# A change to a kernel

A Trainium2 kernel in raw Bass. Each change is traced through the code before it is run; then its result is given, and at the end why.

## The inputs

From the reference program:

~~~python
kernel_name = 'mk_adj_ffn_d1_adj_r2_be3e5a'
~~~

The reference program's inputs, by name, type and shape:

~~~text
x: float32 [3327, 256]
adj: float32 [3327, 3327]
L0_gnn_Wks: float32 [8, 256, 64]
L0_gnn_Wqs: float32 [8, 256, 64]
L0_gnn_Wvs: float32 [8, 256, 64]
L0_gnn_Wo: float32 [8, 64, 256]
L0_ffn_gw1: float32 [256, 128]
L0_ffn_gb1: float32 [128]
L0_ffn_gw2: float32 [128, 8]
L0_ffn_gb2: float32 [8]
L0_ffn_we1: float32 [8, 256, 512]
L0_ffn_be1: float32 [8, 512]
L0_ffn_we2: float32 [8, 512, 256]
L0_ffn_be2: float32 [8, 256]
~~~

## The kernel

This version passes the check below. Parts that the changes do not touch are left out, as marked.

~~~python
from contextlib import ExitStack
import concourse.bass as bass
from concourse import mybir
F32 = mybir.dt.float32
F16 = mybir.dt.float16
BF16 = mybir.dt.bfloat16
I32 = mybir.dt.int32
ALU = mybir.AluOpType
ACT = mybir.ActivationFunctionType
AX = mybir.AxisListType.X
P = 128
NODES = 3327
TILES = -(-NODES // P)
CHUNKS = TILES // 2
N = TILES * P
C = 2 * P
D = 256
KT = D // P
H, DK = 8, 64
# ... lines 20 to 23 left out
E, HID = 8, 512
MT = HID // P
TOP = 2
BIG = -(-(TOP * N - E) // C) + E
BLOCKS = 2 * BIG
# ... lines 29 to 31 left out
TABLES = sum(TABLE.values())
AT = H * DK // P
HI, LO = 0, 1
# ... lines 35 to 44 stand in the diff
assert sum(GROUPS) == TILES and NG % 2 == 0
MAXCOLS = 512
MAXBLOCKS = -(-N // MAXCOLS)
PIECE = 2 * N // H
WITH_GROUP = {6: (2, range(0, 1)), 7: (2, range(1, 3)), 8: (2, range(3, 5)), 1: (1, range(5, 7)),
# ... lines 50 to 55 left out
def by_twos(eng, body):
    for two in range(CHUNKS // 2):
# ... lines 58 to 69 stand in the diff
        s, work, stats = self.s, self.work[:, :, tiles], self.stats[:, tiles]
        v.wait_ge(s["stats"], tiles.stop)
        m0, q0, m1, q1 = (stats[:, :, i] for i in (1, 2, 4, 5))
        v.tensor_tensor(work[:, 1, :], m0, m1, ALU.add).then_inc(s["chain"], 1)
        v.tensor_tensor(work[:, 2, :], m0, m1, ALU.subtract).then_inc(s["chain"], 1)
        v.tensor_tensor(work[:, 3, :], q0, q1, ALU.add).then_inc(s["chain"], 1)
        v.wait_ge(s["chain"], n * 12 + 3)
        v.tensor_scalar(self.moments[:, tiles], work[:, 1, :], 0.5, None, ALU.mult).then_inc(s["chain"], 1)
        v.tensor_tensor(work[:, 4, :], work[:, 2, :], work[:, 2, :], ALU.mult).then_inc(s["chain"], 1)
        v.tensor_scalar(work[:, 0, :], work[:, 3, :], 1.0 / D, EPS, ALU.mult, ALU.add).then_inc(s["chain"], 1)
        v.wait_ge(s["chain"], n * 12 + 6)
        v.tensor_scalar(work[:, 1, :], work[:, 4, :], 0.25, None, ALU.mult).then_inc(s["chain"], 1)
        v.wait_ge(s["chain"], n * 12 + 7)
        v.tensor_tensor(work[:, 0, :], work[:, 0, :], work[:, 1, :], ALU.add).then_inc(s["moments"], 1)
    def reciprocal_deviation(self, v, n, tiles):
        s, work = self.s, self.work[:, :, tiles]
        v.wait_ge(s["std"], n + 1)
        v.reciprocal(work[:, 1, :], self.std[:, tiles]).then_inc(s["chain"], 1)
        v.wait_ge(s["chain"], n * 12 + 8)
        v.tensor_tensor(work[:, 2, :], work[:, 0, :], work[:, 1, :], ALU.mult).then_inc(s["chain"], 1)
        v.wait_ge(s["chain"], n * 12 + 9)
        v.tensor_tensor(work[:, 3, :], work[:, 2, :], work[:, 1, :], ALU.mult).then_inc(s["chain"], 1)
        v.wait_ge(s["chain"], n * 12 + 10)
        v.tensor_scalar(work[:, 4, :], work[:, 3, :], -0.5, 1.5, ALU.mult, ALU.add).then_inc(s["chain"], 1)
        v.wait_ge(s["chain"], n * 12 + 11)
        v.tensor_tensor(self.rstd[:, tiles], work[:, 4, :], work[:, 1, :], ALU.mult).then_inc(s["chain"], 1)
        v.wait_ge(s["chain"], n * 12 + 12)
    def deviation(self, a, n, tiles):
        a.wait_ge(self.s["moments"], n + 1)
        a.activation(self.std[:, tiles], self.work[:, 0, tiles], ACT.Sqrt).then_inc(self.s["std"], 1)
    def centre(self, v, c, i):
        v.wait_ge(self.s["xl"], c + 1)
        for u in range(2):
            v.tensor_scalar(self.xn[:, i, u, :], self.src[:, c * 2 + u, :], self.moments[:, bass.ds(c * 2 + u, 1)],
                            self.rstd[:, bass.ds(c * 2 + u, 1)], ALU.subtract, ALU.mult).then_inc(self.s["xn"], 1)
# ... lines 105 to 111 stand in the diff
        v.wait_ge(self.s["xh"], c + 1)
        v.tensor_tensor(self.xl[:, r], self.xn[:, i], self.xh[:, r], ALU.subtract).then_inc(self.s["xl"], 1)
    def turn(self, sp, c, i):
        r = c % self.buffers
        sp.wait_ge(self.s["xl"], c + 3)
        sp.dma_start_transpose(self.xT[:, bass.ds(c * 2, 2)].rearrange("p t a k n -> p (t a k) n"),
# ... lines 118 to 133 stand in the diff
        n = c + ahead
        use(c, c % 2, [lambda part=part: part(n, n % 2) for part in prepare] if n < CHUNKS else [])
def project(nc, x, adj, w_qk, w_v, eye, q_dram, K, K2, V, spare):
    with ExitStack() as ctx:
        def sb(name, shape, dt):
            return ctx.enter_context(nc.sbuf_tensor(name, shape, dt))
        def ps(name, shape, dt):
            return ctx.enter_context(nc.psum_tensor(name, shape, dt))
        def sem(name):
            return ctx.enter_context(nc.semaphore(name))
        x_all = spare[:, :].rearrange("p (t d) -> p t d", t=TILES)
        flat = K[:, :, :].rearrange("p h n -> p (h n)").bitcast(F32)
# ... lines 146 to 149 left out
        stats = sb("stats", [P, TILES, 6], F32)
        moments = sb("moments", [P, TILES], F32)
        std = sb("std", [P, TILES], F32)
        rstd = sb("rstd", [P, TILES], F32)
        work = sb("work", [P, 5, TILES], F32)
        xn = sb("xn", [P, 2, 2, D], F32)
        rows = sb("rows", [P, 2, 2, 2, D], F16)
        xT = sb("xT", [P, TILES, 2, KT, P], F16)
# ... lines 158 to 160 left out
        norm = {k: sem("norm_" + k) for k in ("stats", "moments", "chain", "std", "xn", "xh", "xl")}
        turned_in = [sem("norm_turned0"), sem("norm_turned1")]
        w_loaded, consts, split_in, adj_in = sem("w_loaded"), sem("consts"), sem("split_in"), sem("adj_in")
# ... lines 164 to 167 left out
        stored = [[sem(f"{what}_stored{half}") for what in ("q_hi", "q_lo", "k_hi", "k_lo")] for half in range(2)]
        block = ctx.enter_context(nc.Block())
        normal = Normalise(norm, turned_in, x_all, stats, xT, (xn, rows), (moments, std, rstd, work))
        @block.sync
        def _(sp):
            sp.dma_start(wqk32, w_qk).then_inc(w_loaded, 16)
            sp.dma_start(wv32, w_v).then_inc(w_loaded, 16)
# ... lines 175 to 177 left out
            for half in range(2):
                for done in stored[half]:
                    sp.sem_inc(done, 16)
            def store_chunk(c):
                for half in range(2):
                    pairs, heads = slice(half * 2, half * 2 + 2), slice(half * 4, half * 4 + 4)
                    sp.wait_ge(qk_free, c * PAIRS + half * 2 + 4)
                    for part in (HI, LO):
                        sp.dma_start(q_dram[part, pairs, :, c, :].rearrange("a d n -> d a n"),
                                     qk[0:DK, part, pairs, :]).then_inc(stored[half][part], 16)
                        sp.dma_start(K[part * DK:(part + 1) * DK, heads, bass.ds(c * C, C)],
                                     qk[DK:P, part, pairs, :].rearrange("d p (a n) -> d (p a) n", a=2)).then_inc(stored[half][2 + part], 16)
            normal.begin(sp)
            def load_piece(k):
                sp.dma_start(spare[:, bass.ds(k * PIECE, PIECE)], adj[k]).then_inc(adj_in, 16)
# ... lines 193 to 228 left out
            v.sem_inc(norm["xl"], 2)
# ... lines 230 to 297 left out
def attend(nc, adj, adj_t, eye, q_dram, K, K2, V, spare, att_dram, w_all, w_dram):
    with ExitStack() as ctx:
        def sb(name, shape, dt):
            return ctx.enter_context(nc.sbuf_tensor(name, shape, dt))
        def ps(name, shape, dt):
            return ctx.enter_context(nc.psum_tensor(name, shape, dt))
        def sem(name):
            return ctx.enter_context(nc.semaphore(name))
# ... lines 306 to 330 left out
        turned_in = [sem(f"turned_in{i}") for i in range(H // 2)]
# ... lines 332 to 419 left out
            def low_half(s, group):
                cols, i = GROUPS[group] * C, group % 2
                g.wait_ge(probs_done, s * NG + group + 3)
                g.tensor_tensor(prob_hl[:, i, LO, 0:cols], prob[:, i, 0:cols], prob_hl[:, i, HI, 0:cols],
                                ALU.subtract).then_inc(pool_lo_done, 1)
# ... lines 425 to 472 left out
            def low_half(s, g):
                n = s * NG + g
                cols = GROUPS[g] * C
                v.wait_ge(probs_done, n + 3)
                v.tensor_tensor(prob_hl[:, g % 2, LO, 0:cols], prob[:, g % 2, 0:cols], prob_hl[:, g % 2, HI, 0:cols],
                                ALU.subtract).then_inc(lo_done, 1)
# ... lines 479 to 582 left out
        def _(pe):
# ... lines 584 to 598 left out
            def score(s, u, h, parity, g, i):
# ... lines 600 to 610 left out
                if i == GROUPS[g] - 1:
                    last.then_inc(scores_done, 1)
            def weigh(s, u, h, g, i):
# ... lines 614 to 618 left out
                for tile in range(2):
# ... lines 620 to 622 left out
                    last = pe.matmul(outp[:, u, tile, 0:DK + 1], prob_hl[:, g % 2, LO, at], V[:, t, h, 0:DK + 1],
                                     start=False, stop=(t == TILES - 1), skip_group_check=True)
                if i == GROUPS[g] - 1:
                    last.then_inc(used, 1)
            pe.sem_inc(scores_done, 1)
            pe.sem_inc(used, 2)
# ... lines 629 to 639 left out
            def pair_of_steps(step, c, pair, parity, nxt, last):
# ... lines 641 to 646 left out
                for u in range(2):
                    s, _, h, _ = the_step(u)
                    for g in range(1, NG + 1):
                        ahead, blocks = WITH_GROUP.get(g, (0, ()))
# ... lines 651 to 664 left out
                            if g == 6 and i == 1:
                                max_blocks()
# ... lines 667 to 673 stand in the diff
        def ps(name, shape, dt):
            return ctx.enter_context(nc.psum_tensor(name, shape, dt))
        def sem(name):
            return ctx.enter_context(nc.semaphore(name))
        x1 = sb("x1", [P, TILES, D], F32)
        w1 = sb("w1", [P, 2, E, KT, HID], F16)
# ... lines 680 to 687 stand in the diff
        be2_sb = sb("be2_sb", [P, E, D], F32)
        before_sb = sb("before_sb", [P, E, E], F32)
        stats = sb("stats1", [P, TILES, 6], F32)
        moments = sb("moments1", [P, TILES], F32)
        std = sb("std1", [P, TILES], F32)
        rstd = sb("rstd1", [P, TILES], F32)
        work = sb("work1", [P, 5, TILES], F32)
# ... lines 695 to 701 left out
        rank = sb("rank", [P, TILES, E], F32)
        pick = sb("pick", [P, TILES, E], F32)
        comb = sb("comb", [P, TILES, E], F32)
# ... lines 705 to 711 stand in the diff
        rows = flat[:, 4 * D:(4 + 2 * ROWS) * D].bitcast(F16).rearrange("p (i u a d) -> p i u a d", i=ROWS, u=2, a=2)
        tables = sb("tables", [P, TABLES], F32)
        upper = sb("upper", [P, P], F16)
        ones = sb("ones", [P, P], F16)
        pick16 = sb("pick16", [P, TILES, E], F16)
        picked = sb("picked", [P, TILES, E], F32)
        product = sb("product", [P, TILES, E], F32)
# ... lines 719 to 729 left out
        weight = sb("weight", [P, TOP * TILES], F32)
        weight_hl = sb("weight_hl", [P, 2, TOP * TILES], F16)
        is_block = hid[:, :, :].rearrange("p u n -> p (u n)").bitcast(F16)[:, 0:TOP * TILES * BLOCKS].rearrange(
            "p (j b) -> p j b", b=BLOCKS)
        is_row = above[:, :, :, :, :].rearrange("p a t e f -> p (a t e f)").bitcast(F16).rearrange("p (j m) -> p j m", m=P)
        facts = xT_or_facts[:, 0:TOP * TILES * 4 * BLOCKS].rearrange("p (j a b) -> p j a b", a=4, b=BLOCKS)
        node = sb("node", [P, 3, BLOCKS], F32)
        source_i = sb("source_i", [P, BLOCKS], I32)
        target_i = sb("target_i", [P, BLOCKS], I32)
        block_weight = sb("block_weight", [P, BLOCKS], F32)
# ... lines 740 to 750 left out
        g2 = smallw[:, :, AT * D + KT * P:]
        hid_ps = ps("hid_ps", [P, 2, MT * C], F32)
        proj = ps("proj", [P, 2, 512], F32)
# ... lines 754 to 772 stand in the diff
        taken_in, taken_turned = [sem(f"taken_in{u}") for u in range(TAKEN)], [sem(f"taken_turned{u}") for u in range(2)]
        y_stored = [sem(f"y_stored{u}") for u in range(2)]
        biased_done, summed = sem("biased_done"), sem("summed")
        both, stored = sem("both"), sem("out_stored")
# ... lines 777 to 783 stand in the diff
            return tables[:, first:first + TABLE[name]]
# ... lines 785 to 791 stand in the diff
            blocks(0)
            with engine.Fori(1, BIG // 2 - 1) as two:
                blocks(two * 2)
            blocks(BIG - 2)
        def over_tiles(engine, body):
            for c in range(CHUNKS - 1):
                for u in range(2):
                    body(c * 2 + u, u)
# ... lines 800 to 805 stand in the diff
                sp.dma_start_transpose(attT_in[:, c % TURNED], att_dram[c].rearrange("t p a d -> (t p) (a d)")).then_inc(att_in[c % TURNED], 16)
# ... lines 807 to 819 stand in the diff
                u, slot = n % 2, n % TAKEN
                sp.wait_ge(taken_in[slot], (n // TAKEN + 1) * 32)
# ... lines 822 to 825 left out
            sp.wait_ge(all_stored, 1)
            load_y(sp, 0)
            for c in range(CHUNKS):
                sp.wait_ge(summed, c + 1)
                sp.dma_start(out[c * C:(c + 1) * C].rearrange("(u p) d -> p u d", p=P),
                             x1[:, c * 2:c * 2 + 2, :]).then_inc(stored, 16)
            sp.wait_ge(stored, 16 * CHUNKS)
        @block.gpsimd
        def _(g):
            g.memset(zeros[:, :], 0.0).then_inc(zeroed, 1)
# ... lines 836 to 841 stand in the diff
            def take(n):
                for h in range(2):
                    g.indirect_dma_start(taken[n % TAKEN][:, h, :], None, xn_dram[:, :],
# ... lines 845 to 861 left out
            for u in range(2):
                g.wait_ge(y_stored[u], 16 * BIG)
# ... lines 864 to 871 stand in the diff
                    v.wait_ge(proj_done, t + 1)
# ... lines 873 to 881 stand in the diff
                        ahead[u]()
# ... lines 883 to 889 stand in the diff
                ins.then_inc(chain, 1)
                v.wait_ge(chain, steps[0])
# ... lines 892 to 901 left out
            normal.wait_all(v)
            this = gate[:, :, :].unsqueeze(3).to_broadcast([P, TILES, E, E])
            other = gate[:, :, :].unsqueeze(2).to_broadcast([P, TILES, E, E])
            link(v.tensor_tensor(above[:, 0], other, this, ALU.is_gt))
            link(v.tensor_tensor(above[:, 1], other, this, ALU.is_equal))
# ... lines 907 to 912 stand in the diff
            v.wait_ge(exp_done, 2)
            link(v.tensor_tensor(comb[:, :, :], gate[:, :, :], pick[:, :, :], ALU.mult))
# ... lines 915 to 923 stand in the diff
            link(v.tensor_tensor(blocks_of[:, :, :], nodes.unsqueeze(2).to_broadcast([P, E, CHUNKS]),
                                 table("multiples").unsqueeze(1).to_broadcast([P, E, CHUNKS]), ALU.is_gt))
            link(v.tensor_reduce(blocks, blocks_of[:, :, :], AX, ALU.add))
# ... lines 927 to 933 left out
            v.sem_inc(experts_done, 1)
            link(v.tensor_scalar(first_place, begin, float(C), None, ALU.mult))
            link(v.tensor_tensor(logits[:, :, :], count_ps[:, 0], first_place.unsqueeze(1).to_broadcast([P, TILES, E]), ALU.add))
            for k in range(TOP):
                at = slice(k * TILES, (k + 1) * TILES)
# ... lines 939 to 948 stand in the diff
            link(v.tensor_tensor(column[:, :], place[:, :], row[:, :], ALU.subtract))
            link(v.tensor_scalar(column[:, :], column[:, :], 1.0 / P, None, ALU.mult))
            USES = TOP * TILES
            link(v.tensor_tensor(is_row, row[:, :].unsqueeze(2).to_broadcast([P, USES, P]),
                                 table("rows").unsqueeze(1).to_broadcast([P, USES, P]), ALU.is_equal))
            link(v.tensor_tensor(is_block[:, :, :], column[:, :].unsqueeze(2).to_broadcast([P, USES, BLOCKS]),
                                 table("blocks").unsqueeze(1).to_broadcast([P, USES, BLOCKS]), ALU.is_equal))
# ... lines 956 to 969 stand in the diff
            link(v.tensor_scalar(node[:, 2], table("blocks"), float(P), table("spare"), ALU.mult, ALU.add))
            link(v.tensor_tensor(node[:, 1], node[:, 1], node[:, 2], ALU.mult))
            link(v.tensor_tensor(node[:, 0], node[:, 0], node[:, 1], ALU.add))
            link(v.tensor_scalar(target_i[:, :], node[:, 0], 0.0, TOP * N + BLOCKS * P - 1.0, ALU.max, ALU.min))
            link(v.tensor_scalar(node[:, 1], node[:, 0], N - 0.5, float(-N), ALU.is_gt, ALU.mult))
# ... lines 975 to 980 stand in the diff
            def weigh(n, u, e):
                v.wait_ge(y_done, n + 3)
                v.tensor_tensor(biased[u], y_ps[:, u, :].rearrange("p (h d) -> p h d", h=2),
                                be2_sb[:, e, :].unsqueeze(1).to_broadcast([P, 2, D]), ALU.add).then_inc(biased_done, 1)
# ... lines 985 to 990 left out
            def blocks(n):
                experts = load_experts(v, n, 2)
                for u in range(2):
                    if not isinstance(n, int) or n + u + 1 < BIG:
# ... lines 995 to 1027 stand in the diff
                    part()
                for u in range(2):
# ... lines 1030 to 1047 stand in the diff
                for m in range(MT):
                    ins = a.activation(hid[:, u, m * C:(m + 1) * C], hid_ps[:, u, m * C:(m + 1) * C], ACT.Gelu,
                                       bias=be1_sb[:, e, m:m + 1])
# ... lines 1051 to 1053 left out
                a.activation(hid_hl[:, u, HI, :], hid[:, u, :], ACT.Copy).then_inc(hid_hi, 1)
# ... lines 1055 to 1062 left out
            over_blocks(a, blocks)
            a.wait_ge(all_stored, 1)
            load_y(a, 1)
# ... lines 1066 to 1072 stand in the diff
                if t >= 2:
                    pe.wait_ge(x1_done, t - 1)
                for n, (ap, wp, k) in enumerate((ap, wp, k) for k in range(AT) for ap, wp in TERMS):
                    last = pe.matmul(proj[:, u, 0:D], attT_in[:, c % TURNED, ap * AT + k, u * P:(u + 1) * P], wo[:, wp, k, :],
                                     start=(n == 0), stop=(n == 3 * AT - 1))
                last.then_inc(proj_done, 1)
            def gate_chunk(c, i):
                normal.wait_turned(pe, c, i)
                for u in range(2):
                    for n, (wp, xp, k) in enumerate((wp, xp, k) for k in range(KT) for wp, xp in TERMS):
                        last = pe.matmul(relu_ps[:, u, 0:P], g1[:, wp, k, :], xT[:, c * 2 + u, xp, k, :],
                                         start=(n == 0), stop=(n == 3 * KT - 1))
                    last.then_inc(relu_in, 1)
                for u in range(2):
                    pe.wait_ge(relu_lo, c * 2 + u + 1)
                    for n, (rp, wp) in enumerate(TERMS):
# ... lines 1089 to 1094 stand in the diff
            pe.wait_ge(consts, 1)
            pe.wait_ge(tables_half, 1)
            earlier, in_tile = count_ps[:, 0], count_ps[:, 1]
            pe.matmul(earlier, upper[:, :], pick16[:, :, :], start=True, stop=False, skip_group_check=True)
            pe.matmul(in_tile, ones[:, :], pick16[:, :, :], start=False, stop=True, skip_group_check=True)
            for back in range(1, TILES):
# ... lines 1101 to 1111 stand in the diff
                    for j, (wp, xp, k) in enumerate((wp, xp, k) for k in range(KT) for wp, xp in ((HI, HI), (HI, LO), (LO, HI))):
                        last = pe.matmul(hid_ps[:, u, m * C:(m + 1) * C], w1[:, wp, e, k, m * P:(m + 1) * P],
                                         takenT[:, u, :, xp, k, :], start=(j == 0), stop=(j == 3 * KT - 1))
                last.then_inc(hid_done, 1)
            def second(n, u, e):
                pe.wait_ge(hid_lo, n + 3)
                pe.wait_ge(biased_done, n + 1)
                for h in range(2):
                    for j, (hp, wp, k) in enumerate((hp, wp, k) for k in range(MT) for hp, wp in ((HI, HI), (HI, LO), (LO, HI))):
                        last = pe.matmul(y_ps[:, u, h * D:(h + 1) * D], hid_hl[:, u, hp, k * C + h * P:k * C + (h + 1) * P],
                                         w2[:, wp, e, k, :], start=(j == 0), stop=(j == 3 * MT - 1))
                last.then_inc(y_done, 1)
            pe.wait_ge(w_loaded, 64)
            pe.wait_ge(node_done, 1)
            pe.sem_inc(y_done, 2)
# ... lines 1127 to 1132 stand in the diff
            def blocks(n):
                more = not isinstance(n, int) or n + 2 < BIG
# ... lines 1135 to 1139 left out
                        first(n + u + 2, u, experts[u + 2])
                if more:
# ... lines 1142 to 1148 stand in the diff
    with (nc.sbuf_tensor("K", [P, H, N], F16) as K, nc.sbuf_tensor("K2", [P, 2, N], F16) as K2,
          nc.sbuf_tensor("V", [P, TILES, H, VW], F16) as V, nc.sbuf_tensor("spare", [P, 2 * N], F32) as spare):
        project(nc, x, adj, w_qk, w_v, eye, q_dram, K, K2, V, spare)
# ... lines 1152 to 1158 stand in the diff
    from concourse.bass_utils import run_bass_kernel_spmd
    f = {k: np.asarray(v) for k, v in inputs.items()}
    pad = N - NODES
    x = np.pad(f["x"], ((0, pad), (0, 0)))
    adj = np.pad(f["adj"], ((0, pad), (0, pad)))
    def pieces(a):
        a = a.reshape(CHUNKS, P, H, PIECE).transpose(0, 2, 1, 3).reshape(CHUNKS * H, P, PIECE)
        return np.pad(a, ((0, 1), (0, 0), (0, 0)))
    by_query = adj.reshape(CHUNKS, 2, P, N).transpose(0, 2, 1, 3)
    by_key = adj.reshape(CHUNKS, C, TILES, P).transpose(0, 3, 2, 1)
    w_qk = np.concatenate([f["L0_gnn_Wqs"], f["L0_gnn_Wks"]], axis=2).reshape(H, KT, P, 2 * DK).transpose(2, 1, 0, 3)
# ... lines 1170 to 1182 stand in the diff
        "eye": np.eye(P, dtype=np.float32),
        "before": np.tril(np.ones((E, E), np.float32), -1).reshape(1, E * E),
# ... lines 1185 to 1202 left out
~~~

## The check

Each version is built for the chip and then run in the instruction-level simulator with its race detector on. The run must end, and the outputs must be finite and agree with the reference within bounds. A version can fail by a data race, a semaphore race, a deadlock, NaN or inf, wrong values, a read of memory that it has not written, or a refusal by the build. The simulator fills memory that was never written with NaN and refuses most reads of bytes that still belong to an earlier tile.

## Change 1, to the kernel above

~~~diff
--- before.py
+++ after.py
@@ -35,10 +35,13 @@
 LOADS = ((0, 5), (5, 10), (10, CHUNKS))
 FIRST_TILES, OTHER_TILES = slice(0, 2 * LOADS[0][1]), slice(2 * LOADS[0][1], TILES)
 X_LOADS = ((0, 3), (3, 8), (8, CHUNKS))
-TURNED = 6
+TURNED = 8
 EXPERT = KT * HID + MT * D
-W_PIECE = -(-E * EXPERT // (CHUNKS * H))
+SMALL = AT * D + KT * P + E
+W_PIECE = -(-(E * EXPERT + SMALL) // (CHUNKS * H))
 ROWS = 4
+EARLY = 7
+EARLY_TILES, LATE_TILES = slice(0, 2 * EARLY), slice(2 * EARLY, TILES)
 GROUPS = [4, 3, 3, 3, 3, 3, 3, 4]
 FIRST = [sum(GROUPS[:g]) for g in range(len(GROUPS))]
 NG = len(GROUPS)
@@ -58,12 +61,12 @@
         for i in range(2):
             body(two * 2 + i, i)
 class Normalise:
-    def __init__(self, sems, turned_in, src, stats, xT, half, small, landings=16):
+    def __init__(self, sems, turned_in, src, stats, xT, half, small, rows_stored=None):
         self.s, self.turned_in, self.src, self.stats, self.xT = sems, turned_in, src, stats, xT
         self.xn, self.rows = half
         self.xh, self.xl = self.rows[:, :, :, HI, :], self.rows[:, :, :, LO, :]
         self.moments, self.std, self.rstd, self.work = small
-        self.landings, self.buffers = landings, len(turned_in)
+        self.rows_stored, self.buffers = rows_stored, len(turned_in)
     def stats_of(self, v, t):
         v.bn_stats(self.stats[:, t, :], self.src[:, t, :]).then_inc(self.s["stats"], 1)
     def variance(self, v, n, tiles):
@@ -105,7 +108,9 @@
     def high(self, a, c, i):
         r = c % self.buffers
         a.wait_ge(self.s["xn"], c * 2 + 2)
-        a.wait_ge(self.turned_in[r], self.landings * (c // self.buffers + 1))
+        a.wait_ge(self.turned_in[r], 16 * (c // self.buffers + 1))
+        if self.rows_stored and c >= self.buffers:
+            a.wait_ge(self.rows_stored[r], 16 * (c // self.buffers))
         a.activation(self.xh[:, r], self.xn[:, i], ACT.Copy).then_inc(self.s["xh"], 1)
     def low(self, v, c, i):
         r = c % self.buffers
@@ -118,16 +123,18 @@
                                self.rows[:, r].rearrange("p u a d -> p (u a d)")).then_inc(self.turned_in[r], 16)
     def begin(self, sp):
         for turned in self.turned_in:
-            sp.sem_inc(turned, self.landings)
+            sp.sem_inc(turned, 16)
     def wait_turned(self, pe, c, i):
-        pe.wait_ge(self.turned_in[c % self.buffers], self.landings * (c // self.buffers + 2))
+        pe.wait_ge(self.turned_in[c % self.buffers], 16 * (c // self.buffers + 2))
     def wait_all(self, engine):
         for r, turned in enumerate(self.turned_in):
-            engine.wait_ge(turned, self.landings * (1 + len(range(r, CHUNKS, self.buffers))))
+            engine.wait_ge(turned, 16 * (1 + len(range(r, CHUNKS, self.buffers))))
+            if self.rows_stored:
+                engine.wait_ge(self.rows_stored[r], 16 * len(range(r, CHUNKS, self.buffers)))
 TURNS = (CHUNKS - 3) // 2
 assert TURNS + 3 == H and all(2 * (2 * two + 4) * H >= TILES * (two + 1) for two in range(TURNS))
-def over_ahead(eng, prepare, use, ahead=2):
-    for c in range(ahead):
+def over_ahead(eng, prepare, use, ahead=2, prepared=0):
+    for c in range(prepared, ahead):
         for part in prepare:
             part(c, c % 2)
     for c in range(CHUNKS):
@@ -667,7 +674,7 @@
                         for i in range(GROUPS[g - 1]):
                             weigh(s, u, h, g - 1, i)
             written_out(pair_of_steps)
-def mix(nc, x, att_dram, xn_dram, y_dram, table_values, w_o, gw1, gb1, gw2, gb2, w_dram, be1, be2, before, out):
+def mix(nc, x, att_dram, xn_dram, y_dram, table_values, gb1, gb2, w_dram, be1, be2, before, out):
     with ExitStack() as ctx:
         def sb(name, shape, dt):
             return ctx.enter_context(nc.sbuf_tensor(name, shape, dt))
@@ -680,8 +687,7 @@
         w2 = sb("w2", [P, 2, E, MT, D], F16)
         stage1 = sb("stage1", [P, 2, KT, HID], F32)
         stage2 = sb("stage2", [P, 2, MT, D], F32)
-        small32 = sb("small32", [P, AT * D + KT * P + E], F32)
-        smallw = sb("smallw", [P, 2, AT * D + KT * P + E], F16)
+        smallw = sb("smallw", [P, 2, SMALL], F16)
         gb1_sb = sb("gb1_sb", [P, 1], F32)
         gb2_sb = sb("gb2_sb", [P, E], F32)
         be1_sb = sb("be1_sb", [P, E, MT], F32)
@@ -705,7 +711,8 @@
         gmax = sb("gmax", [P, 4, TILES], F32)
         xT_or_facts = sb("xT1", [P, max(TILES * 2 * KT * P, TOP * TILES * 4 * BLOCKS)], F16)
         xT = xT_or_facts[:, 0:TILES * 2 * KT * P].rearrange("p (t a k n) -> p t a k n", a=2, k=KT, n=P)
-        attT_in = xT_or_facts[:, 0:TURNED * 2 * AT * C].rearrange("p (s a n) -> p s a n", s=TURNED, n=C)
+        attT_in = w2[:, :, :, :, :].rearrange("p a e k n -> p (a e k n)")[:, 0:TURNED * 2 * AT * C].rearrange(
+            "p (s a n) -> p s a n", s=TURNED, n=C)
         above = sb("above", [P, 2, TILES, E, E], F32)
         flat = above[:, :, :, :, :].rearrange("p a t e f -> p (a t e f)")
         xn = flat[:, 0:4 * D].rearrange("p (i u d) -> p i u d", i=2, u=2)
@@ -754,19 +761,20 @@
         logit_ps = ps("logit_ps", [P, TILES, E], F32)
         count_ps = ps("count_ps", [P, 2, TILES, E], F32)
         relu_ps = proj
-        map_ps = proj[:, 0, 0:4 * BLOCKS]
+        map_ps = [proj[:, u, 0:2 * BLOCKS] for u in range(2)]
         y_ps = proj
         norm = {k: sem("norm1_" + k) for k in ("stats", "moments", "chain", "std", "xn", "xh", "xl")}
         turned_in = [sem(f"norm1_landed{r}") for r in range(ROWS)]
+        rows_stored = [sem(f"rows_stored{r}") for r in range(ROWS)]
         small_in, const_in = sem("small_in"), sem("const_in")
         x_in = [sem(f"x_in{i}") for i in range(len(X_LOADS))]
         att_in = [sem(f"att_in{i}") for i in range(TURNED)]
-        small_hi, small_lo, consts = sem("small_hi"), sem("small_lo"), sem("constsm")
+        consts = sem("constsm")
         w_loaded = sem("w_loaded")
         proj_done, x1_done = sem("proj_done"), sem("x1_done")
         relu_in, relu_hi, relu_lo, logit_done = sem("relu_in"), sem("relu_hi"), sem("relu_lo"), sem("logit_done")
         chain, exp_done = sem("gate_chain"), sem("exp_done")
-        spare_set, zeroed, y_in, all_stored = sem("spare_set"), sem("zeroed"), [[sem(f"y_in{k}_{c}") for c in range(CHUNKS)] for k in range(TOP)], sem("all_stored")
+        spare_set, zeroed, y_in, all_stored = sem("spare_set"), sem("zeroed"), [sem(f"y_in{c}") for c in range(CHUNKS)], sem("all_stored")
         tables_in, tables_half = sem("tables_in"), sem("tables_half")
         pick_done, counted, experts_done, sorted_done, mapped, node_done = (
             sem("pick_done"), sem("counted"), sem("experts_done"), sem("sorted_done"), sem("mapped"), sem("node_done"))
@@ -777,7 +785,7 @@
         hid_done, gelu_done, hid_hi, hid_lo, y_done, y_ready = (
             sem("hid_done"), sem("gelu_done"), sem("hid_hi"), sem("hid_lo"), sem("y_done"), sem("y_ready"))
         block = ctx.enter_context(nc.Block())
-        normal = Normalise(norm, turned_in, x1, stats, xT, (xn, rows), (moments, std, rstd, work), 32)
+        normal = Normalise(norm, turned_in, x1, stats, xT, (xn, rows), (moments, std, rstd, work), rows_stored)
         def table(name):
             names = list(TABLE)
             first = sum(TABLE[n] for n in names[:names.index(name)])
@@ -785,7 +793,7 @@
         def load_y(engine, k):
             for c in range(CHUNKS):
                 engine.dma_start(y_back[k][:, c * 2:c * 2 + 2, :],
-                                 y_dram[k * N + c * C:k * N + (c + 1) * C].rearrange("(u p) d -> p u d", p=P)).then_inc(y_in[k][c], 16)
+                                 y_dram[k * N + c * C:k * N + (c + 1) * C].rearrange("(u p) d -> p u d", p=P)).then_inc(y_in[c], 16)
         def load_experts(engine, n, count):
             return [engine.value_load(experts_i[0:1, bass.ds(n + k, 1)], min_val=0, max_val=E - 1) for k in range(count)]
         def over_blocks(engine, blocks):
@@ -800,6 +808,7 @@
             body(TILES - 2, 0)
         @block.sync
         def _(sp):
+            normal.begin(sp)
             for c in range(CHUNKS):
                 if c >= TURNED:
                     sp.wait_ge(proj_done, 2 * (c - TURNED) + 2)
@@ -807,13 +816,8 @@
             sp.wait_ge(zeroed, 1)
             sp.dma_start(xn_dram[N:N + P].rearrange("p (a n) -> p a n", a=2),
                          zeros[:, :].unsqueeze(1).to_broadcast([P, 2, D])).then_inc(spare_set, 16)
-            normal.begin(sp)
-            def store_rows(c, i):
-                normal.turn(sp, c, i)
-                sp.dma_start(xn_dram[bass.ds(c * C, C)].rearrange("(u p) n -> p u n", p=P),
-                             rows[:, c % ROWS].rearrange("p u a d -> p u (a d)")).then_inc(turned_in[c % ROWS], 16)
-            by_twos(sp, store_rows)
-            store_rows(CHUNKS - 1, 0)
+            for c in range(CHUNKS):
+                normal.turn(sp, c, c % 2)
             normal.wait_all(sp)
             sp.wait_ge(spare_set, 16)
             for n in range(BIG):
@@ -836,6 +840,10 @@
             g.wait_ge(zeroed, 1)
             g.memset(ones[:, :], 1.0).then_inc(consts, 1)
             g.wait_ge(consts, 1)
+            for c in range(CHUNKS):
+                g.wait_ge(norm["xl"], c + 3)
+                g.dma_start(xn_dram[bass.ds(c * C, C)].rearrange("(u p) n -> p u n", p=P),
+                            rows[:, c % ROWS].rearrange("p u a d -> p u (a d)")).then_inc(rows_stored[c % ROWS], 16)
             g.wait_ge(node_done, 1)
             normal.wait_all(g)
             g.wait_ge(spare_set, 16)
@@ -864,8 +872,6 @@
             g.sem_inc(all_stored, 1)
         @block.vector
         def _(v):
-            v.wait_ge(small_hi, 1)
-            v.tensor_tensor(smallw[:, LO, :], small32[:, :], smallw[:, HI, :], ALU.subtract).then_inc(small_lo, 1)
             for (first, end), loaded in zip(X_LOADS, x_in):
                 v.wait_ge(loaded, 16)
                 for t in range(2 * first, 2 * end):
@@ -873,9 +879,15 @@
                     v.tensor_tensor(x1[:, t, :], proj[:, t % 2, 0:D], x1[:, t, :], ALU.add).then_inc(x1_done, 1)
                     v.wait_ge(x1_done, t + 1)
                     v.bn_stats(stats[:, t, :], x1[:, t, :]).then_inc(norm["stats"], 1)
-            normal.variance(v, 0, slice(0, TILES))
-            normal.reciprocal_deviation(v, 0, slice(0, TILES))
-            v.sem_inc(norm["xl"], 2)
+                    if t == EARLY_TILES.stop - 1:
+                        normal.variance(v, 0, EARLY_TILES)
+                        normal.reciprocal_deviation(v, 0, EARLY_TILES)
+                        v.sem_inc(norm["xl"], 2)
+                    c, part = divmod(t - EARLY_TILES.stop, 2)
+                    if 0 <= c < ROWS:
+                        (normal.centre, normal.low)[part](v, c, c % 2)
+            normal.variance(v, 1, LATE_TILES)
+            normal.reciprocal_deviation(v, 1, LATE_TILES)
             def relu_low(c, i, ahead):
                 for u in range(2):
                     if ahead:
@@ -883,7 +895,7 @@
                     v.wait_ge(relu_hi, c * 2 + u + 1)
                     v.tensor_tensor(relu_hl[:, u, LO, :], relu[:, u, :], relu_hl[:, u, HI, :], ALU.subtract).then_inc(relu_lo, 1)
             v.wait_ge(const_in, 80)
-            over_ahead(v, (lambda c, i: normal.centre(v, c, i), lambda c, i: normal.low(v, c, i)), relu_low, ROWS)
+            over_ahead(v, (lambda c, i: normal.centre(v, c, i), lambda c, i: normal.low(v, c, i)), relu_low, ROWS, ROWS)
             steps = [0]
             def link(ins):
                 steps[0] += 1
@@ -907,6 +919,9 @@
             link(v.tensor_tensor(above[:, 1], above[:, 1], before_sb[:, :, :].unsqueeze(1).to_broadcast([P, TILES, E, E]), ALU.mult))
             link(v.tensor_tensor(above[:, 0], above[:, 0], above[:, 1], ALU.add))
             link(v.tensor_reduce(rank[:, :, :], above[:, 0], AX, ALU.add))
+            v.wait_ge(tables_in, 16)
+            link(v.tensor_scalar(pick16[:, :, :], rank[:, :, :], TOP - 0.5, None, ALU.is_lt))
+            v.sem_inc(pick_done, 1)
             link(v.tensor_scalar(pick[:, :, :], rank[:, :, :], 1.5, None, ALU.is_lt))
             link(v.tensor_reduce(gmax[:, 0, :], gate[:, :, :], AX, ALU.max))
             link(v.tensor_tensor(logits[:, :, :], gate[:, :, :], over_experts(gmax[:, 0, :]), ALU.subtract))
@@ -915,9 +930,6 @@
             link(v.tensor_reduce(gmax[:, 1, :], comb[:, :, :], AX, ALU.add))
             link(v.reciprocal(gmax[:, 2, :], gmax[:, 1, :]))
             link(v.tensor_tensor(comb[:, :, :], comb[:, :, :], over_experts(gmax[:, 2, :]), ALU.mult))
-            v.wait_ge(tables_in, 16)
-            link(v.tensor_scalar(pick16[:, :, :], rank[:, :, :], TOP - 0.5, None, ALU.is_lt))
-            v.sem_inc(pick_done, 1)
             v.wait_ge(counted, 1)
             nodes, blocks, begin, end, first_place = (counts[:, i, :] for i in range(5))
             link(v.tensor_reduce(nodes, count_ps[:, 1].rearrange("p t e -> p e t"), AX, ALU.add))
@@ -939,10 +951,6 @@
                 link(v.tensor_scalar(picked[:, :, :], rank[:, :, :], float(k), None, ALU.is_equal))
                 link(v.tensor_tensor(product[:, :, :], picked[:, :, :], logits[:, :, :], ALU.mult))
                 link(v.tensor_reduce(place[:, at], product[:, :, :], AX, ALU.add))
-                link(v.tensor_tensor(product[:, :, :], picked[:, :, :], comb[:, :, :], ALU.mult))
-                link(v.tensor_reduce(weight[:, at], product[:, :, :], AX, ALU.add))
-            link(v.tensor_scalar(weight_hl[:, HI], weight[:, :], 1.0, None, ALU.mult))
-            link(v.tensor_tensor(weight_hl[:, LO], weight[:, :], weight_hl[:, HI], ALU.subtract))
             link(v.tensor_copy(place_i[:, :], place[:, :]))
             link(v.tensor_scalar(row_i[:, :], place_i[:, :], P - 1, None, ALU.bitwise_and))
             link(v.tensor_copy(row[:, :], row_i[:, :]))
@@ -956,14 +964,9 @@
             link(v.tensor_tensor(facts[:, :, 0], is_block[:, :, :],
                                  table("uses").unsqueeze(2).to_broadcast([P, USES, BLOCKS]), ALU.mult))
             link(v.tensor_scalar(facts[:, :, 1], is_block[:, :, :], table("row"), None, ALU.mult))
-            for part in (HI, LO):
-                link(v.tensor_tensor(facts[:, :, 2 + part], is_block[:, :, :],
-                                     weight_hl[:, part].unsqueeze(2).to_broadcast([P, USES, BLOCKS]), ALU.mult))
             v.sem_inc(sorted_done, 1)
             v.wait_ge(mapped, 1)
-            facts_ps = map_ps.rearrange("p (a b) -> p a b", a=4)
-            link(v.tensor_scalar(node[:, 2], facts_ps[:, 2], 1.0, None, ALU.mult))
-            link(v.tensor_tensor(block_weight[:, :], node[:, 2], facts_ps[:, 3], ALU.add))
+            facts_ps = map_ps[0].rearrange("p (a b) -> p a b", a=2)
             link(v.tensor_scalar(node[:, 0], facts_ps[:, 0], float(P), float(-P), ALU.mult, ALU.add))
             link(v.tensor_tensor(node[:, 0], node[:, 0], facts_ps[:, 1], ALU.add))
             link(v.tensor_scalar(node[:, 1], facts_ps[:, 0], 0.5, None, ALU.is_lt))
@@ -975,6 +978,17 @@
             link(v.tensor_tensor(node[:, 0], node[:, 0], node[:, 1], ALU.add))
             link(v.tensor_scalar(source_i[:, :], node[:, 0], 0.0, N + P - 1.0, ALU.max, ALU.min))
             v.sem_inc(node_done, 1)
+            for k in range(TOP):
+                at = slice(k * TILES, (k + 1) * TILES)
+                link(v.tensor_scalar(picked[:, :, :], rank[:, :, :], float(k), None, ALU.is_equal))
+                link(v.tensor_tensor(product[:, :, :], picked[:, :, :], comb[:, :, :], ALU.mult))
+                link(v.tensor_reduce(weight[:, at], product[:, :, :], AX, ALU.add))
+            link(v.tensor_scalar(weight_hl[:, HI], weight[:, :], 1.0, None, ALU.mult))
+            link(v.tensor_tensor(weight_hl[:, LO], weight[:, :], weight_hl[:, HI], ALU.subtract))
+            for part in (HI, LO):
+                link(v.tensor_tensor(facts[:, :, 2 + part], is_block[:, :, :],
+                                     weight_hl[:, part].unsqueeze(2).to_broadcast([P, USES, BLOCKS]), ALU.mult))
+            v.sem_inc(sorted_done, 1)
             def low_half(n, u):
                 v.wait_ge(hid_hi, n + 1)
                 v.tensor_tensor(hid_hl[:, u, LO, :], hid[:, u, :], hid_hl[:, u, HI, :], ALU.subtract).then_inc(hid_lo, 1)
@@ -995,33 +1009,35 @@
                         low_half(n + u + 1, (u + 1) % 2)
                     weigh(n + u, u, experts[u])
             v.sem_inc(hid_lo, 2)
+            low_half(0, 0)
+            v.wait_ge(mapped, 2)
+            weights_ps = map_ps[1].rearrange("p (a b) -> p a b", a=2)
+            link(v.tensor_scalar(node[:, 2], weights_ps[:, HI], 1.0, None, ALU.mult))
+            link(v.tensor_tensor(block_weight[:, :], node[:, 2], weights_ps[:, LO], ALU.add))
             v.sem_inc(biased_done, 2)
-            low_half(0, 0)
             over_blocks(v, blocks)
             for c in range(CHUNKS):
                 a, y0, y1 = (rows_[:, c * 2:c * 2 + 2, :] for rows_ in (x1, *y_back))
-                v.wait_ge(y_in[0][c], 16)
+                v.wait_ge(y_in[c], 32)
                 v.tensor_tensor(a, a, y0, ALU.add).then_inc(both, 1)
                 v.wait_ge(both, c + 1)
-                v.wait_ge(y_in[1][c], 16)
                 v.tensor_tensor(a, a, y1, ALU.add).then_inc(summed, 1)
         @block.scalar
         def _(a):
-            a.dma_start(small32[:, 0:AT * D].rearrange("p (k n) -> p k n", k=AT), w_o).then_inc(small_in, 16)
-            a.dma_start(small32[:, AT * D:AT * D + KT * P].rearrange("p (k n) -> p k n", k=KT), gw1).then_inc(small_in, 16)
-            a.dma_start(small32[:, AT * D + KT * P:], gw2).then_inc(small_in, 16)
+            a.dma_start(smallw[:, :, :], w_dram[:, :, E * EXPERT:E * EXPERT + SMALL]).then_inc(small_in, 16)
             for (first, end), loaded in zip(X_LOADS, x_in):
                 tiles = slice(2 * first, 2 * end)
                 a.dma_start(x1[:, tiles, :], x.rearrange("(t p) d -> p t d", p=P)[:, tiles, :]).then_inc(loaded, 16)
-            a.wait_ge(small_in, 48)
-            a.activation(smallw[:, HI, :], small32[:, :], ACT.Copy).then_inc(small_hi, 1)
             a.dma_start(tables[:, :], table_values).then_inc(tables_in, 16)
             a.dma_start(gb1_sb[:, :], gb1).then_inc(const_in, 16)
             a.dma_start(gb2_sb[:, :], gb2.to_broadcast([P, E])).then_inc(const_in, 16)
             a.dma_start(be1_sb[:, :, :], be1).then_inc(const_in, 16)
             a.dma_start(be2_sb[:, :, :].rearrange("p e d -> p (e d)"), be2.to_broadcast([P, E * D])).then_inc(const_in, 16)
             a.dma_start(before_sb[:, :, :].rearrange("p e d -> p (e d)"), before.to_broadcast([P, E * E])).then_inc(const_in, 16)
-            normal.deviation(a, 0, slice(0, TILES))
+            normal.deviation(a, 0, EARLY_TILES)
+            for c in range(ROWS):
+                normal.high(a, c, c % 2)
+            normal.deviation(a, 1, LATE_TILES)
             a.wait_ge(const_in, 80)
             def relu_high(c, i, ahead):
                 for part in ahead:
@@ -1030,18 +1046,19 @@
                     a.wait_ge(relu_in, c * 2 + u + 1)
                     a.activation(relu[:, u, :], relu_ps[:, u, 0:P], ACT.Relu, bias=gb1_sb[:, 0:1])
                     a.activation(relu_hl[:, u, HI, :], relu_ps[:, u, 0:P], ACT.Relu, bias=gb1_sb[:, 0:1]).then_inc(relu_hi, 1)
-            over_ahead(a, (lambda c, i: normal.high(a, c, i),), relu_high, ROWS)
+            over_ahead(a, (lambda c, i: normal.high(a, c, i),), relu_high, ROWS, ROWS)
             for w, first in ((w1, 0), (w2, E * KT * HID)):
                 for part in (HI, LO):
                     a.dma_start(w[:, part].rearrange("p e k n -> p (e k n)"),
                                 w_dram[:, part, first:first + E * KT * HID]).then_inc(w_loaded, 16)
             a.wait_ge(chain, 3)
             a.activation(gate[:, :, :], logits[:, :, :], ACT.Exp).then_inc(exp_done, 1)
-            a.wait_ge(chain, 14)
+            a.wait_ge(chain, 15)
             a.activation(gate[:, :, :], logits[:, :, :], ACT.Exp).then_inc(exp_done, 1)
             a.wait_ge(tables_in, 16)
             a.activation(upper[:, :], table("upper"), ACT.Copy).then_inc(tables_half, 1)
             a.wait_ge(experts_done, 1)
+            a.wait_ge(sorted_done, 2)
             def gelus(n, u, e):
                 a.wait_ge(hid_done, n + 1)
                 a.wait_ge(hid_lo, n + 1)
@@ -1066,7 +1083,7 @@
         @block.tensor
         def _(pe):
             TERMS = ((HI, HI), (LO, HI), (HI, LO))
-            pe.wait_ge(small_lo, 1)
+            pe.wait_ge(small_in, 16)
             for t in range(TILES):
                 c, u = divmod(t, 2)
                 pe.wait_ge(att_in[c % TURNED], 16 * (c // TURNED + 1))
@@ -1089,6 +1106,7 @@
                         last = pe.matmul(logit_ps[:, c * 2 + u, :], relu_hl[:, u, rp, :], g2[:, wp, :],
                                          start=(n == 0), stop=(n == 2))
                     last.then_inc(logit_done, 1)
+            pe.wait_ge(x1_done, TILES)
             by_twos(pe, gate_chunk)
             gate_chunk(CHUNKS - 1, 0)
             pe.wait_ge(pick_done, 1)
@@ -1101,11 +1119,14 @@
                 last = pe.matmul(earlier[:, back:, :], ones[:, :], pick16[:, 0:TILES - back, :], start=False,
                                  stop=(back == TILES - 1), skip_group_check=True)
             last.then_inc(counted, 1)
-            pe.wait_ge(sorted_done, 1)
-            for j in range(TOP * TILES):
-                last = pe.matmul(map_ps, is_row[:, j, :], facts[:, j].rearrange("p a b -> p (a b)"), start=(j == 0),
-                                 stop=(j == TOP * TILES - 1))
-            last.then_inc(mapped, 1)
+            def map_facts(half):
+                pe.wait_ge(sorted_done, half + 1)
+                for j in range(TOP * TILES):
+                    last = pe.matmul(map_ps[half], is_row[:, j, :],
+                                     facts[:, j, 2 * half:2 * half + 2].rearrange("p a b -> p (a b)"), start=(j == 0),
+                                     stop=(j == TOP * TILES - 1))
+                last.then_inc(mapped, 1)
+            map_facts(0)
             def first(n, u, e):
                 pe.wait_ge(taken_turned[u], (n - u) * 8 + 16)
                 for m in range(MT):
@@ -1127,6 +1148,7 @@
             experts = load_experts(pe, 0, 2)
             for n in range(2):
                 first(n, n, experts[n])
+            map_facts(1)
             carried = [pe.alloc_register(f"carried{k}") for k in range(2)]
             for k in range(2):
                 pe.reg_mov(carried[k], experts[k])
@@ -1142,7 +1164,7 @@
                     for k in range(2):
                         pe.reg_mov(carried[k], experts[2 + k])
             over_blocks(pe, blocks)
-def gat_moe(nc, x, adj, adj_t, w_qk, w_v, w_o, gw1, gb1, gw2, gb2, w_all, be1, be2, eye, before, table_values, out):
+def gat_moe(nc, x, adj, adj_t, w_qk, w_v, gb1, gb2, w_all, be1, be2, eye, before, table_values, out):
     q_dram = nc.dram_tensor("q_dram", [2, PAIRS, DK, CHUNKS, 2 * C], F16, kind="Internal").ap()
     w_dram = nc.dram_tensor("w_dram", [P, 2, CHUNKS * H * W_PIECE], F16, kind="Internal").ap()
     att_dram = nc.dram_tensor("att_dram", [CHUNKS, 2, P, 2, H * DK], F16, kind="Internal").ap()
@@ -1152,7 +1174,7 @@
         attend(nc, adj, adj_t, eye, q_dram, K, K2, V, spare, att_dram, w_all, w_dram)
     xn_dram = nc.dram_tensor("xn_dram", [N + P, 2 * D], F16, kind="Internal").ap()
     y_dram = nc.dram_tensor("y_dram", [TOP * N + BLOCKS * P, D], F32, kind="Internal").ap()
-    mix(nc, x, att_dram, xn_dram, y_dram, table_values, w_o, gw1, gb1, gw2, gb2, w_dram, be1, be2, before, out)
+    mix(nc, x, att_dram, xn_dram, y_dram, table_values, gb1, gb2, w_dram, be1, be2, before, out)
 def kernel(**inputs):
     import numpy as np
     import concourse.bacc as bacc
@@ -1170,13 +1192,14 @@
     w_v = f["L0_gnn_Wvs"].reshape(H, KT, P, DK).transpose(2, 1, 0, 3).reshape(P, KT, H * DK)
     w_o = f["L0_gnn_Wo"].reshape(AT, P, D).transpose(1, 0, 2)
     both_layers = [f["L0_ffn_we1"].reshape(E, KT, P, HID), f["L0_ffn_we2"].reshape(E, MT, P, D)]
-    flat = np.concatenate([w.transpose(2, 0, 1, 3).reshape(P, -1) for w in both_layers], axis=1)
+    gates = [f["L0_ffn_gw1"].reshape(KT, P, P).transpose(1, 0, 2).reshape(P, -1), f["L0_ffn_gw2"]]
+    flat = np.concatenate([w.transpose(2, 0, 1, 3).reshape(P, -1) for w in both_layers] + [w_o.reshape(P, -1)] + gates, axis=1)
     flat = np.pad(flat, ((0, 0), (0, (CHUNKS * H + 1) * W_PIECE - flat.shape[1])))
     by_piece = flat.reshape(P, CHUNKS * H + 1, W_PIECE).transpose(1, 0, 2)
     arrays = {
-        "x": x, "adj": pieces(by_query), "adj_t": pieces(by_key), "w_qk": w_qk, "w_v": w_v, "w_o": w_o,
-        "gw1": f["L0_ffn_gw1"].reshape(KT, P, P).transpose(1, 0, 2), "gb1": f["L0_ffn_gb1"].reshape(P, 1),
-        "gw2": f["L0_ffn_gw2"], "gb2": f["L0_ffn_gb2"].reshape(1, E),
+        "x": x, "adj": pieces(by_query), "adj_t": pieces(by_key), "w_qk": w_qk, "w_v": w_v,
+        "gb1": f["L0_ffn_gb1"].reshape(P, 1),
+        "gb2": f["L0_ffn_gb2"].reshape(1, E),
         "w_all": by_piece,
         "be1": f["L0_ffn_be1"].reshape(E, MT, P).transpose(2, 0, 1),
         "be2": f["L0_ffn_be2"].reshape(1, E * D),
~~~

### Trace

1. Hunks in order:
- Constants: TURNED 6 to 8, SMALL = 1288, W_PIECE 158 to 170, EARLY = 7 (tiles 0..13 and 14..25).
- Normalise: every landing counts 16; a separate `rows_stored` list is waited on in `high` and `wait_all`; `over_ahead` gains `prepared`.
- mix: `small32` goes, `smallw` is loaded from `w_dram`, `attT_in` becomes a view of `w2`, `map_ps` becomes two slices in two banks, `y_in` has one semaphore per chunk.
- SP: `begin` comes first; it only turns rows. GpSimd stores rows to `xn_dram`.
- Vector: early variance and chunks 0..3 interleaved with the projections; `pick16` earlier; weights after `node_done`.
- Scalar: early `high`, chain 14 to 15, `sorted_done` 2. PE: `small_in`, `x1_done` wait, `map_facts` in halves.
- Host: w_o, gw1, gw2 packed into `w_all`.

2. Packing. E*EXPERT = 8*2048 = 16384; plus 1288 is 17672; over 104 pieces, 170 each, 17680 columns. The host pads to 105*170 = 17850. The slice 16384:17672 is in range. Field order w_o (1024), gw1 as [P, KT, P] (256), gw2 (8) agrees with `g2 = smallw[:, :, AT * D + KT * P:]`. `attend` writes this tensor in left-out lines. Mix printed no wait for `w_dram` before its old w1/w2 loads, so the printed lines place its ordering in `attend`; the exact line cannot be checked. PE alone uses `smallw` and opens with `pe.wait_ge(small_in, 16)`, the full count of the one DMA.

3. `attT_in` in `w2`: 8*2*4*256 = 16384 elements, and `w2` holds 2*8*4*256 = 16384. Exact fit. Can the w2 load overtake a projection read? Scalar issues it after `over_ahead`, whose last trip waits `relu_in` 26. PE increments that after all projections, and matmuls complete in program order, as the Trainium skill's TensorE page states. The transposes into those bytes had landed, by PE's `att_in` waits. Slot reuse: c=8 waits `proj_done` 2, chunk 0's two tiles; c=12 waits 10. Closed.

4. Early normalisation, vector loop. At t=13, bn_stats brings "stats" to 14 = tiles.stop; `variance(0)` uses chain 3, 6, 7 and reciprocal 8..12. Then `sem_inc(xl, 2)`. divmod(-1, 2) at t=13 gives c=-1, skipped. t=14 centre(0), t=15 low(0), ..., t=21 low(3); t=22 gives c=4, skipped. Centre(0) reads tiles 0 and 1, and moments columns 0 and 1, inside 0..13. Centre(2) waits xl 3, which low(0) supplied. `variance(1)` waits stats 26 and counts 12+3 up to 24; `deviation` waits moments 1 then 2. Chunks 7..12 are centred only after that.

5. Deadlock? Low(0) waits `xh` 1 from Scalar. Scalar now has only DMA issues before `deviation(0)`; the removed `small_in` wait guarded only the removed conversion. `high(0)` waits xn 2 and `turned_in[0]` 16, supplied by SP's first instructions. For c<4 there is no store wait. SP may block on `proj_done`, which PE gives as Vector advances; no engine in this ring waits on SP's turns before the projections end. `over_ahead(..., ROWS, ROWS)` prepares range(4,4), nothing, and continues at n=4.

6. Rows ring. high(4) waits `turned_in[0]` 32 (begin plus turn 0) and `rows_stored[0]` 16 (store 0). high(12): 64 and 48. Both readers of a slot are covered. The GpSimd store waits xl c+3, reached with low(c), which itself followed `xh`. wait_all counts: r=0 has chunks 0,4,8,12, so 80 and 64; r=1..3 have three, so 64 and 48. Vector passes `wait_all` before writing `above`, which lies over rows. GpSimd passes it before gathers read `xn_dram`. Each semaphore has at most one DMA in flight. GpSimd's plain stores are not transposes; the transposes in mix all issue on SP, one stream.

7. xT was formerly under `attT_in`; now it is not, so early turns hit free bytes. PE writes `relu_ps = proj` in gate_chunk: could Vector still read proj? `pe.wait_ge(x1_done, TILES)` stands before it.

8. Chain count: the old 14th link must be the `logits` subtraction: backwards gmax 13, pick 12, rank 11, add 10, mult 9, is_equal 8, is_gt 7, leaving six in omitted lines, consistent with the passing 14. With pick16 inserted, the subtraction is 15. `tables_in` is waited before it and still precedes each table use. `pick_done` follows a completed link; PE then needs `tables_half`, which follows chain 15, and Vector reaches 15 without PE. No cycle.

9. Halved map. `facts[:, j, 0:2]` flattens to 136 columns; banks 0 and 1 of proj are separate. Vector waits mapped 1, computes node indices from two planes, and issues `node_done`. The weights then reuse picked, product, comb, rank; none of these is rewritten in the printed lines. `is_block` lies in `hid`: can Gelu overwrite it? Scalar has `a.wait_ge(sorted_done, 2)` before any gelu, after the last linked read. `is_row` and facts stay live until map_facts(1), while gathers now run beside them. The definitions of `taken` and `takenT` are left out; the printed lines do not show that they overlap.

10. PE order: first(0), first(1), map_facts(1). Neither first needs Vector beyond `node_done` and sorting. Vector: hid_lo 2, low_half(0), then mapped 2; Scalar's gelu for n=0 needs hid_done 1 and hid_lo 1. No ring. second(0) writes bank 0 of y_ps, second(1) bank 1: both wait `biased_done`, whose initial 2 comes only after `link` completed the `block_weight` read. `node[:, 2]` is rewritten after source_i and target_i were finished. Weigh follows block_weight in Vector order.

11. `y_in[c]` 32: two DMAs of 16 from SP and Scalar are all its increments, so 32 means both landed; intermediate counts are never waited on. In mix, SBUF shrinks by small32's 5152 bytes. No new operand is illegal: GpSimd touches SBUF and DRAM only.

12. Weighing: no fault follows from a printed line. The riskiest new access is the late use of `is_block` inside `hid`, closed by the `sorted_done` 2 wait; next is w2 over `attT_in`, closed by `relu_in`. The unseen aliases of `taken` remain the residual doubt. The forecast is a pass.

Verdict before the run: it passes the check (chance of passing: 82 in 100).

### Result

The version passed the check. It also gave the right result on a Trainium2 chip.

## Why change 1 passed

A near version failed with a data race:

~~~text
PsumBankConflict: PSUM bank conflict (core 0): DVE READ(proj) and the earlier PE WRITE(proj) both use PSUM bank 4, partitions 0-31, and nothing orders them: the earlier instruction is PE instruction #21690 and engine DVE is only synchronized with PE instructions through #21672.
Prior Instruction I-41868 :  PE Matmult out=[dt.float32@proj_set:[[1024, 128], [1, 128]]] in=[dt.float16@xT1_set+384:[[14144, 128], [1, 128]], dt.float16@smallw_set+1152:[[2576, 128], [1, 128]]] start_tensor_calc=False stop_tensor_calc=True tile_size=(128, 128) tile_position=(0, 0)  update:S[relu_in]++1
[cut]
~~~

From that version to this one:

~~~diff
--- before.py
+++ after.py
@@ -775,5 +775,5 @@
         relu_in, relu_hi, relu_lo, logit_done = sem("relu_in"), sem("relu_hi"), sem("relu_lo"), sem("logit_done")
         chain, exp_done = sem("gate_chain"), sem("exp_done")
-        spare_set, zeroed, y_in, all_stored = sem("spare_set"), sem("zeroed"), [[sem(f"y_in{k}_{c}") for c in range(CHUNKS)] for k in range(TOP)], sem("all_stored")
+        spare_set, zeroed, y_in, all_stored = sem("spare_set"), sem("zeroed"), [sem(f"y_in{c}") for c in range(CHUNKS)], sem("all_stored")
         tables_in, tables_half = sem("tables_in"), sem("tables_half")
         pick_done, counted, experts_done, sorted_done, mapped, node_done = (
@@ -794,5 +794,5 @@
             for c in range(CHUNKS):
                 engine.dma_start(y_back[k][:, c * 2:c * 2 + 2, :],
-                                 y_dram[k * N + c * C:k * N + (c + 1) * C].rearrange("(u p) d -> p u d", p=P)).then_inc(y_in[k][c], 16)
+                                 y_dram[k * N + c * C:k * N + (c + 1) * C].rearrange("(u p) d -> p u d", p=P)).then_inc(y_in[c], 16)
         def load_experts(engine, n, count):
             return [engine.value_load(experts_i[0:1, bass.ds(n + k, 1)], min_val=0, max_val=E - 1) for k in range(count)]
@@ -1019,8 +1019,7 @@
             for c in range(CHUNKS):
                 a, y0, y1 = (rows_[:, c * 2:c * 2 + 2, :] for rows_ in (x1, *y_back))
-                v.wait_ge(y_in[0][c], 16)
+                v.wait_ge(y_in[c], 32)
                 v.tensor_tensor(a, a, y0, ALU.add).then_inc(both, 1)
                 v.wait_ge(both, c + 1)
-                v.wait_ge(y_in[1][c], 16)
                 v.tensor_tensor(a, a, y1, ALU.add).then_inc(summed, 1)
         @block.scalar
@@ -1108,4 +1107,5 @@
                                          start=(n == 0), stop=(n == 2))
                     last.then_inc(logit_done, 1)
+            pe.wait_ge(x1_done, TILES)
             by_twos(pe, gate_chunk)
             gate_chunk(CHUNKS - 1, 0)
~~~

The place most easily broken is `proj`, which `relu_ps = proj` reuses. Before the change, `gate_chunk` could not start early: `wait_turned` depended on normalised rows, and the variance covered all TILES, so every read of `proj` had finished.

Now chunk 0 is centred at t=14 and lowered at t=15, so its turn can land while projections still run. In the projection loop PE's last wait, for t=25, is `pe.wait_ge(x1_done, t - 1)`, that is 24, which leaves Vector's reads of tiles 24 and 25 open. `pe.wait_ge(x1_done, TILES)` requires all 26.

The near version lacks that line. Its message names a DVE read and a PE write of `proj` in bank 4. The write increments `relu_in`, and its operand `xT1_set+384` is tile 0, LO, k=1: the last gate matmul of chunk 0, u=0. The read is likely tile 24: #21672 and #21690 are 18 apart, matching 12 projection matmuls for tile 25 plus 6 gate matmuls. The `y_in` lines also differ but touch no PSUM.

The deciding rule is that two engines' accesses to one bank and quadrant must be ordered; the message applies it, and the Trainium skill's PSUM page says a simultaneous pair raises an error. The near version on a chip: not run.

The trace in hindsight. Step 7 decided it: it asked whether Vector could still read `proj` and closed that with `pe.wait_ge(x1_done, TILES)`, without naming tiles 24 and 25 as the ones at stake. Step 9 is false where it says of picked, product, comb, rank that "none of these is rewritten": the moved loop itself rewrites `picked` and `product`; only `comb` and `rank` stay unwritten. It is harmless, since both are recomputed from `rank` and `comb` before use. The other recounted figures hold. Steps 2, 8 and 9 rested partly on left-out lines: the `w_dram` ordering, six omitted links, and the definitions of `taken` and `takenT`. The pass shows no fault from these in the checked run, and the chip result was right; the left-out lines themselves remain unseen.

To carry over. When normalisation starts before a projection loop ends, check each PSUM bank that the next stage reuses: the loop's own wait may leave the last two reads unordered with the new writes, so those reads must be ordered before the writes, as here by a wait for the full count.
